# A change to a kernel

A Trainium2 kernel in Tile for eight cores. Each change is traced through the code before it is run; then its result is given, and at the end why.

## The inputs

From the reference program:

~~~python
kernel_name = 'mk_flamingo_gated_d1_seqx_r4_4439c9'
~~~

The reference program's inputs, by name, type and shape, before any split over the cores:

~~~text
x: bfloat16 [4, 512, 512]
ctx_2048: bfloat16 [4, 512, 512]
g_xattn: bfloat16 [1]
g_ffn: bfloat16 [1]
L0_ffn_Wa: bfloat16 [512, 1536]
L0_ffn_Wp: bfloat16 [512, 512]
L0_ffn_w_std: bfloat16 [16]
L0_ffn_w_rec: bfloat16 [16]
~~~

## The kernel

This version passes the check below.

~~~python
import contextlib
import functools
import numpy as np
import ml_dtypes
import concourse.bass as bass
from concourse import mybir
from concourse.libnrt import PhysicalAddress, get_dma_mask_from_physical, logical_to_physical_core_id
ALU = mybir.AluOpType
ACT = mybir.ActivationFunctionType
AX = mybir.AxisListType
BF = mybir.dt.bfloat16
F16 = mybir.dt.float16
F32 = mybir.dt.float32
I32 = mybir.dt.int32
I16 = mybir.dt.int16
POOL = mybir.EngineType.Pool
SP = mybir.EngineType.SP
SUM_LO, SUM_HI = 1e-28, 1e28
RND = float(1.5 * 2**30)
def input_shard_spec():
    return {
        "x": (("core_a", "core_b"), None, None),
        "ctx_2048": (("core_a", "core_b"), "hbm", None),
    }
def _const_table():
    t = np.zeros((128, 512), np.float32)
    p = np.arange(128)
    t[:, 0:128] = np.eye(128)
    t[:, 128:256] = p[:, None] <= p[None, :]
    for h in range(16):
        mine = p // 32 == h % 4
        t[h, 256:384] = mine & (p % 32 < 24)
        t[h, 384:512] = mine & (p % 32 >= 24)
    return t.astype(ml_dtypes.bfloat16)
def _half_table():
    t = np.zeros((2, 16, 10), np.float32)
    for m in range(2):
        for i in range(8):
            t[m, 8 * m + i, i // 4] = 1.0
            t[m, 8 * m + i, 2 + i] = 1.0
    return t.reshape(32, 10).astype(ml_dtypes.bfloat16)
@functools.cache
def _phys(logical, node):
    return logical_to_physical_core_id(logical, node, trn_type="TRN2")
@functools.cache
def _mask(a, b):
    return get_dma_mask_from_physical(a, b)
def _route(arm, r):
    lg = arm.logical
    dst = _phys(lg - lg % 8 + r, arm.node_id_4)
    pa = PhysicalAddress.from_phys(dst)
    m = _mask(arm.pa.phys, dst)
    return dict(pid=pa.pnc, routing_id=pa.rid, dma_engine_mask=m), bin(m).count("1")
def kernel(tc, ins, outs):
    nc = tc.nc
    v, s, g, pe = nc.vector, nc.scalar, nc.gpsimd, nc.tensor
    out = outs[0]
    ctab = nc.inline_tensor(_const_table(), name="ctab")
    htab = nc.inline_tensor(_half_table(), name="htab")
    s.preload_act_table_set("natural_log_exp_and_others")
    h = nc.sync.snap(nc.sync.partition_id() % 2)
    with tc.sbuf_pool(name="sb", bufs=1) as sb, tc.psum_pool(name="ps", bufs=1) as ps:
        def psA(dt=F32, shape=(128, 512)):
            return ps.tile(list(shape), dt, tag="A", bufs=6, name="A")
        def psO(dt, shape):
            return ps.tile(list(shape), dt, tag="O", bufs=2, name="O")
        def T(shape, dt, name):
            return sb.tile(list(shape), dt, name=name)
        wqr = T([128, 2, 4, 256], BF, "wqr")
        xnr = [T([128, 2, 4, 128], BF, f"xnr{a}") for a in range(2)]
        xr = T([128, 2, 2, 256], BF, "xr")
        yr = [T([128, 2, 2, 256], BF, "yrA"), T([128, 2, 2, 128], BF, "yrC"), T([128, 2, 2, 128], BF, "yrD")]
        ev = [T([128, 8, 256], BF, f"ev{t}") for t in range(4)]
        flags = T([1, 8, 32], F32, "flags")
        cb = T([128, 512], BF, "cb")
        hs = T([16, 10], BF, "hs")
        xt = T([128, 2, 512], BF, "xt")
        ct = T([128, 2, 512], BF, "ct")
        wqk = T([128, 4, 2, 192], BF, "wqk")
        wlo = T([128, 4, 2, 64], BF, "wlo")
        wv = T([128, 4, 256], BF, "wv")
        wp = T([128, 4, 256], BF, "wp")
        gg = T([128, 2], BF, "gg")
        wsr = T([16, 2], BF, "wsr")
        c_in = ins["ctx_2048"][0].rearrange("(j p) d -> j p d", p=128)
        x_in = ins["x"][0].rearrange("(a two p) d -> two a p d", two=2, p=128)
        wa_in = ins["L0_ffn_Wa"].rearrange("(k p) c -> p k c", p=128)
        for j in range(2):
            s.dma_start(out=ct[:, j], in_=c_in[j])
        s.dma_start(out=cb[:], in_=ctab[:])
        for a in range(2):
            nc.sync.dma_start(out=xt[:, a], in_=x_in[bass.ds(h, 1), a][0])
        nc.sync.dma_start(out=gg[:, 0:1], in_=ins["g_xattn"][:].unsqueeze(0).to_broadcast([128, 1]))
        nc.sync.dma_start(out=gg[:, 1:2], in_=ins["g_ffn"][:].unsqueeze(0).to_broadcast([128, 1]))
        nc.sync.dma_start(out=wsr[:, 0:1], in_=ins["L0_ffn_w_std"][:].unsqueeze(1))
        nc.sync.dma_start(out=wsr[:, 1:2], in_=ins["L0_ffn_w_rec"][:].unsqueeze(1))
        nc.sync.dma_start(out=hs[:], in_=htab.rearrange("(h p) c -> h p c", h=2)[bass.ds(h, 1)][0])
        for i in range(2):
            nc.sync.dma_start(out=wlo[:, :, i], in_=wa_in[:, :, 1280 + 128 * i:1408 + 128 * i][:, :, bass.ds(h * 64, 64)])
        for i in range(2):
            nc.sync.dma_start(out=wqk[:, :, i], in_=wa_in[:, :, 384 * i:384 * i + 384][:, :, bass.ds(h * 192, 192)])
        nc.sync.dma_start(out=wv[:], in_=wa_in[:, :, 768:1280][:, :, bass.ds(h * 256, 256)])
        ident = cb[:, 0:128]
        cst = T([128, 4], F32, "cst")
        v.memset(cst[:, 1:2], 1e-5)
        VA = T([128, 4, 8, 33], BF, "VA")
        g.memset(VA[:, :, :, 32:33], 1.0)
        tg = T([128, 2], F32, "tg")
        tg1 = T([128, 1], F32, "tg1")
        with tc.collective(
            replica_groups=[list(range(8))], sems=12,
            shared_outs=[wqr[:], flags[:], xr[:], *[t[:] for t in (*xnr, *yr, *ev)]],
        ) as cc:
            def send(parts, engines=(POOL,)):
                for arm in tc.SwitchCoreId(list(engines)):
                    k = arm.logical % 8
                    total = {}
                    for sem, dst, src, r, acq in parts(k & 1, k):
                        kw, inc = _route(arm, r)
                        cc.remote_dma(dst, src, remote_sem=cc.sems[sem], **kw)
                        total.setdefault(sem, [0, acq])[0] += inc
                    for sem, (inc, acq) in total.items():
                        cc.wait_inc(cc.sems[sem], inc, acquire=[acq])
            ms = contextlib.ExitStack()
            ms.enter_context(tc.manual_schedule(engines={mybir.EngineType.DVE, mybir.EngineType.Activation, mybir.EngineType.PE, POOL}))
            am = T([128, 8], BF, "am")
            am1 = T([8, 1], F32, "am1")
            amB = T([8, 128], BF, "amB")
            wq, wdq = (T([128, 4, 2], F32, n) for n in ("wq", "wdq"))
            wh = T([128, 4, 2, 128], F16, "wh")
            wo = T([128, 4, 2, 128], BF, "wo")
            st = T([128, 4, 6], F32, "st")
            mv = T([128, 2, 2], F32, "mv")
            nm = T([128, 2], F32, "nm")
            rs = T([128, 2], F32, "rs")
            xm = T([128, 2, 512], F32, "xm")
            ax, xs, xq, xdq = (T([128, 2, 4], F32, n) for n in ("ax", "xs", "xq", "xdq"))
            xh = T([128, 2, 512], F16, "xh")
            xb = T([128, 2, 512], BF, "xb")
            u16 = T([16, 1], F32, "u16")
            uB = T([16, 128], BF, "uB")
            u8 = T([128, 8], F32, "u8")
            wc = T([16, 2], F32, "wc")
            r16 = T([16, 2, 2], BF, "r16")
            qs = T([128, 2], F32, "qs")
            wh8 = T([128, 4, 2, 8, 32], BF, "wh8")
            df = T([128, 4, 8, 8], F32, "df")
            b4 = lambda ap: ap.rearrange("p (b c) -> p b c", b=4)
            f4 = lambda ap: ap.rearrange("p k j c -> p (k j) c")
            bc = lambda ap: ap.rearrange("p k j -> p (k j)").unsqueeze(2).to_broadcast([128, 4, 128])
            hd = lambda ap: ap.rearrange("p k (h d) -> p k h d", h=8)
            def busy(n):
                scr = psO(F32, (128, 512))
                for _ in range(n):
                    pe.matmul(scr[:], lhsT=ident, rhs=cb[:], start=True, stop=True)
            def rnd(ap):
                w = ap.bitcast(I16)
                v.tensor_scalar(out=w, in0=w, scalar1=RND, scalar2=RND, op0=ALU.add, op1=ALU.subtract)
            def deq_w(eng, e):
                eng.tensor_tensor(out=f4(wo[:, 2 * e:2 * e + 2]), in0=f4(wh[:, 2 * e:2 * e + 2]), in1=bc(wdq[:, 2 * e:2 * e + 2]), op=ALU.mult)
            def deq_x(eng, a):
                eng.tensor_tensor(out=b4(xb[:, a]), in0=b4(xh[:, a]), in1=xdq[:, a].unsqueeze(2).to_broadcast([128, 4, 128]), op=ALU.mult)
            def center(a):
                s.activation(out=xm[:, a], in_=xt[:, a], func=ACT.Identity, bias=nm[:, a:a + 1])
            def rstd(a):
                s.activation(out=rs[:, a:a + 1], in_=mv[:, a, 1:2], func=ACT.Ln, bias=cst[:, 1:2])
                s.activation(out=rs[:, a:a + 1], in_=rs[:, a:a + 1], func=ACT.Exp, scale=-0.5)
            def amax_x(a):
                v.tensor_reduce(out=ax[:, a], in_=b4(xm[:, a]), axis=AX.X, op=ALU.max, apply_absolute_value=True)
            g.tensor_scalar(out=u16[:], in0=wsr[:, 1:2], scalar1=0.1, scalar2=None, op0=ALU.is_gt)
            g.tensor_scalar(out=wc[:], in0=wsr[:], scalar1=1e-8, scalar2=None, op0=ALU.max)
            g.tensor_copy(out=uB[:], in_=u16[:].to_broadcast([16, 128]))
            for i in range(2):
                g.tensor_scalar(out=r16[:, i], in0=hs[:, 0:2], scalar1=wc[:, i:i + 1], scalar2=None, op0=ALU.mult)
            for j in range(2):
                v.tensor_reduce(out=am[:, 4 * j:4 * j + 4], in_=b4(ct[:, j]), axis=AX.X, op=ALU.max, apply_absolute_value=True)
            wT = [psA(BF, (128, 2, 2, 128)) for _ in range(2)]
            for j in range(2):
                for kb in range(4):
                    pe.transpose(wT[kb // 2][:, kb % 2, j], ct[:, j, kb * 128:kb * 128 + 128], ident)
            amT = psA(BF, (8, 128))
            pe.transpose(amT[:], am[:], ident)
            v.bn_stats(out=st[:, 0], in_=xt[:, 0])
            v.tensor_reduce(out=am1[:], in_=amT[:], axis=AX.X, op=ALU.max)
            v.bn_aggr(out=mv[:, 0], in_=st[:, 0])
            v.tensor_copy(out=amB[:], in_=am1[:].to_broadcast([8, 128]))
            v.tensor_scalar(out=nm[:, 0:1], in0=mv[:, 0, 0:1], scalar1=-1.0, scalar2=None, op0=ALU.mult)
            amP = psA(F32, (128, 8))
            pe.matmul(amP[:], lhsT=amB[:], rhs=cb[0:8, 0:8], start=True, stop=True)
            busy(8)
            pu = psO(F32, (128, 8))
            pe.matmul(pu[:], lhsT=uB[:], rhs=hs[:, 2:10], start=True, stop=True)
            psc = psO(F32, (128, 2))
            for i in range(2):
                pe.matmul(psc[:], lhsT=cb[0:16, 256 + 128 * i:384 + 128 * i], rhs=r16[:, i], start=i == 0, stop=i == 1)
            busy(3)
            center(0)
            rstd(0)
            v.bn_stats(out=st[:, 1], in_=xt[:, 1])
            v.tensor_scalar(out=wdq[:].rearrange("p k j -> p j k"), in0=amP[:].rearrange("p (j k) -> p j k", j=2),
                            scalar1=1e-6, scalar2=256.0 / 448.0, op0=ALU.max, op1=ALU.mult)
            v.bn_aggr(out=mv[:, 1], in_=st[:, 1])
            v.reciprocal(out=wq[:], in_=wdq[:])
            v.tensor_scalar(out=nm[:, 1:2], in0=mv[:, 1, 0:1], scalar1=-1.0, scalar2=None, op0=ALU.mult)
            v.tensor_tensor(out=f4(wh[:, 0:2]), in0=f4(wT[0][:]), in1=bc(wq[:, 0:2]), op=ALU.mult)
            for kb in range(2, 4):
                for j in range(2):
                    s.activation(out=wh[:, kb, j], in_=wT[1][:, kb - 2, j], func=ACT.Copy, scale=wq[:, kb, j:j + 1])
            rnd(wh[:, 0:2])
            deq_w(g, 0)
            rnd(wh[:, 2:4])
            s.activation(out=tg[:], in_=gg[:], func=ACT.Exp, scale=2.0)
            for kb in range(2, 4):
                for j in range(2):
                    s.activation(out=wo[:, kb, j], in_=wh[:, kb, j], func=ACT.Copy, scale=wdq[:, kb, j:j + 1])
            s.activation(out=wp[:, 0, 0:1], in_=wdq[:, 0, 0:1], func=ACT.Copy)
            nc.sync.dma_start(out=wp[:], in_=ins["L0_ffn_Wp"].rearrange("(k p) c -> p k c", p=128)[:, :, bass.ds(h * 256, 256)])
            flat = wo[:].rearrange("p k j c -> p (k j c)")
            send(lambda m, k: [(0, wqr[:, m].rearrange("p k c -> p (k c)"), flat, r, wqr[:]) for r in (k ^ 1, k)])
            center(1)
            rstd(1)
            amax_x(0)
            v.tensor_scalar(out=tg[:], in0=tg[:], scalar1=1.0, scalar2=None, op0=ALU.add)
            v.tensor_scalar(out=xs[:, 0], in0=ax[:, 0], scalar1=rs[:, 0:1], scalar2=1e-4, op0=ALU.mult, op1=ALU.max)
            v.reciprocal(out=tg[:], in_=tg[:])
            v.reciprocal(out=xq[:, 0], in_=xs[:, 0])
            v.tensor_scalar(out=tg[:], in0=tg[:], scalar1=-2.0, scalar2=1.0, op0=ALU.mult, op1=ALU.add)
            v.tensor_scalar(out=xq[:, 0], in0=xq[:, 0], scalar1=rs[:, 0:1], scalar2=448.0 / 256.0, op0=ALU.mult, op1=ALU.mult)
            v.tensor_scalar(out=tg1[:], in0=tg[:, 0:1], scalar1=256.0 / 448.0, scalar2=None, op0=ALU.mult)
            v.tensor_tensor(out=b4(xh[:, 0]), in0=b4(xm[:, 0]), in1=xq[:, 0].unsqueeze(2).to_broadcast([128, 4, 128]), op=ALU.mult)
            v.tensor_scalar(out=xdq[:, 0], in0=xs[:, 0], scalar1=tg1[:], scalar2=None, op0=ALU.mult)
            rnd(xh[:, 0])
            deq_x(v, 0)
            amax_x(1)
            v.tensor_scalar(out=xs[:, 1], in0=ax[:, 1], scalar1=rs[:, 1:2], scalar2=1e-4, op0=ALU.mult, op1=ALU.max)
            v.reciprocal(out=xq[:, 1], in_=xs[:, 1])
            v.tensor_scalar(out=xq[:, 1], in0=xq[:, 1], scalar1=rs[:, 1:2], scalar2=448.0 / 256.0, op0=ALU.mult, op1=ALU.mult)
            v.tensor_scalar(out=xdq[:, 1], in0=xs[:, 1], scalar1=tg1[:], scalar2=None, op0=ALU.mult)
            s.activation(out=u8[:], in_=pu[:], func=ACT.Copy)
            s.activation(out=qs[:], in_=psc[:], func=ACT.Copy, scale=float(1 / np.sqrt(32.0)))
            v.tensor_tensor(out=b4(xh[:, 1]), in0=b4(xm[:, 1]), in1=xq[:, 1].unsqueeze(2).to_broadcast([128, 4, 128]), op=ALU.mult)
            ql, kl = hd(wlo[:, :, 0]), hd(wlo[:, :, 1])
            ub = u8[:].unsqueeze(1).unsqueeze(3).to_broadcast([128, 4, 8, 8])
            g.tensor_tensor(out=df[:], in0=kl, in1=ql, op=ALU.subtract)
            g.tensor_copy(out=wh8[:, :, 0, :, 0:24], in_=hd(wqk[:, :, 0]))
            g.tensor_copy(out=wh8[:, :, 1, :, 0:24], in_=hd(wqk[:, :, 1]))
            g.tensor_tensor(out=df[:], in0=df[:], in1=ub, op=ALU.mult)
            for i in (1, 0):
                g.tensor_tensor(out=wh8[:, :, i, :, 24:32], in0=(ql, kl)[i], in1=df[:], op=(ALU.add, ALU.subtract)[i])
            xqT = T([128, 2, 4, 128], BF, "xqT")
            x1 = T([128, 2, 512], BF, "x1")
            xn = T([128, 2, 512], BF, "xn")
            xno = T([128, 2, 4, 128], BF, "xno")
            mv2 = T([128, 2, 2], F32, "mv2")
            rs2 = T([128, 2], F32, "rs2")
            def transposes(src, e):
                pt = psA(BF, (128, 2, 128))
                for kb in range(2):
                    pe.transpose(pt[:, kb], src[:, (2 * e + kb) * 128:(2 * e + kb) * 128 + 128], ident)
                return pt
            p1s = [psA(), psA()]
            def turn1(a):
                pe.matmul(p1s[a][:], lhsT=ident, rhs=xt[:, a], start=True, stop=False)
                for e in range(2):
                    pt = transposes(xb[:, a], e)
                    s.activation(out=xqT[:, a, 2 * e:2 * e + 2], in_=pt[:], func=ACT.Copy)
            def xattn(a):
                for kb in range(4):
                    pe.matmul(p1s[a][:], lhsT=xqT[:, a, kb], rhs=wqr[:, :, kb], start=False, stop=kb == 3)
            def stats2(a):
                v.bn_stats(out=st[:, 2 + a], in_=p1s[a][:])
            def rstd2(a):
                v.bn_aggr(out=mv2[:, a], in_=st[:, 2 + a])
                s.activation(out=rs2[:, a:a + 1], in_=mv2[:, a, 1:2], func=ACT.Ln, bias=cst[:, 1:2])
                s.activation(out=rs2[:, a:a + 1], in_=rs2[:, a:a + 1], func=ACT.Exp, scale=-0.5)
            def norm2(a):
                v.tensor_scalar(out=xn[:, a], in0=p1s[a][:], scalar1=mv2[:, a, 0:1], scalar2=rs2[:, a:a + 1],
                                op0=ALU.subtract, op1=ALU.mult)
            def turn2(a):
                pts = [transposes(xn[:, a], e) for e in range(2)]
                if a == 0:
                    s.activation(out=xno[:, a, 0:2], in_=pts[0][:], func=ACT.Copy)
                else:
                    v.tensor_copy(out=xno[:, a, 0:2], in_=pts[0][:])
                v.tensor_copy(out=xno[:, a, 2:4], in_=pts[1][:])
                fl = lambda ap: ap.rearrange("p k c -> p (k c)")
                send(lambda m, k: [(1 + a, fl(xnr[a][:, m]), fl(xno[:, a]), r, xnr[a][:]) for r in (k ^ 1, k)])
            turn1(0)
            xattn(0)
            busy(4)
            stats2(0)
            rnd(xh[:, 1])
            rstd2(0)
            deq_x(v, 1)
            turn1(1)
            norm2(0)
            turn2(0)
            xattn(1)
            s.activation(out=x1[:, 0], in_=p1s[0][:], func=ACT.Copy)
            busy(1)
            stats2(1)
            rstd2(1)
            KT = T([128, 2, 2, 256], BF, "KT")
            QT = T([128, 2, 2, 256], BF, "QT")
            def proj_qk(a, i, gi, q_act=False):
                pk = psA(F32, (128, 256))
                for kt in range(4):
                    pe.matmul(pk[:], lhsT=wh8[:, kt, i, 4 * gi:4 * gi + 4].rearrange("p h d -> p (h d)"),
                              rhs=xnr[a][:, :, kt], start=kt == 0, stop=kt == 3)
                if i == 1:
                    s.activation(out=KT[:, a, gi], in_=pk[:], func=ACT.Copy)
                elif q_act:
                    s.activation(out=QT[:, a, gi], in_=pk[:], func=ACT.Copy, scale=qs[:, gi:gi + 1])
                else:
                    v.tensor_scalar(out=QT[:, a, gi], in0=pk[:], scalar1=qs[:, gi:gi + 1], scalar2=None, op0=ALU.mult)
            def proj_v(a, j):
                pv = psA(F32, (128, 256))
                for kt in range(4):
                    pe.matmul(pv[:], lhsT=xnr[a][:, j, kt], rhs=wv[:, kt], start=kt == 0, stop=kt == 3)
                v.tensor_scalar(out=VA[:, 2 * a + j, :, 0:32], in0=pv[:].rearrange("p (h d) -> p h d", h=8),
                                scalar1=tg[:, 1:2], scalar2=None, op0=ALU.mult)
            CH = [(0, 1), (2,), (3,)]
            NT = [2, 1, 1]
            yb = [T([128, 2, NT[c], 128], BF, f"yb{c}") for c in range(3)]
            yo = [T([128, NT[c], 2, 128], BF, f"yo{c}") for c in range(3)]
            RL = T([128, 32], F32, "RL")
            rl = [RL[:, a:b].rearrange("p (g t h) -> p g t h", g=2, h=4) for a, b in ((0, 16), (16, 24), (24, 32))]
            def blocks(c):
                col, runs, at = 0, [], {}
                for j in range(CH[c][-1] + 1):
                    t0 = max(j, CH[c][0])
                    runs.append((j, t0, col))
                    for t in range(t0, CH[c][-1] + 1):
                        at[j, t] = col
                        col += 128
                return runs, at, col
            def scores(c, q):
                runs, at, w = blocks(c)
                bank = [psA(), psA()]
                for j, t0, col in runs:
                    n_t = CH[c][-1] + 1 - t0
                    for e in range(2):
                        gi, hh = (2 * q + e) // 4, (2 * q + e) % 4
                        rows = slice(32 * hh, 32 * hh + 32)
                        pe.matmul(bank[e][:, col:col + 128 * n_t], lhsT=KT[rows, j // 2, gi, 128 * (j % 2):128 * (j % 2) + 128],
                                  rhs=QT[rows, t0 // 2, gi, 128 * (t0 % 2):128 * (t0 % 2) + 128 * n_t],
                                  start=True, stop=True, tile_position=(32 * hh, 0))
                Ps = []
                for e in range(2):
                    P = sb.tile([128, 512], BF, tag="P", bufs=24, name="P")
                    s.activation(out=P[:, 0:w], in_=bank[e][:, 0:w], func=ACT.Exp)
                    Ps.append(P)
                return Ps
            def mask(c, P):
                w = blocks(c)[2]
                dg = P[:, 0:w].rearrange("p (b c) -> p b c", c=128)
                dg = dg[:, 0:3:2] if c == 0 else dg[:, w // 128 - 1:w // 128]
                v.tensor_tensor(out=dg, in0=dg, in1=cb[:, 128:256].unsqueeze(1).to_broadcast([128, NT[c], 128]), op=ALU.mult)
            Ob = {}
            def pv(c, n, P):
                gi, hh = n // 4, n % 4
                _, at, _ = blocks(c)
                if hh == 0:
                    Ob[c, gi] = psO(F32, (128, NT[c], 4, 33))
                O = Ob[c, gi]
                for i, t in enumerate(CH[c]):
                    for j in range(t + 1):
                        pe.matmul(O[:, i, hh], lhsT=P[:, at[j, t]:at[j, t] + 128], rhs=VA[:, j, n], start=j == 0, stop=j == t)
                if hh == 3:
                    r = rl[c][:, gi]
                    v.reciprocal(out=r, in_=O[:, :, :, 32])
                    v.tensor_tensor(out=yb[c][:, gi].rearrange("p t (h d) -> p t h d", h=4), in0=O[:, :, :, 0:32],
                                    in1=r.unsqueeze(3).to_broadcast([128, NT[c], 4, 32]), op=ALU.mult)
            def y_out(c, gi):
                py = psO(BF, (128, NT[c], 128))
                for i in range(NT[c]):
                    pe.transpose(py[:, i], yb[c][:, gi, i], ident)
                v.tensor_copy(out=yo[c][:, :, gi], in_=py[:])
            mine = [T([128, 256], BF, f"mine{t}") for t in range(4)]
            def exchange_y(c):
                f = lambda ap: ap.rearrange("p a b -> p (a b)") if NT[c] == 1 else ap.rearrange("p a b -> p (a b)")
                src = yo[c][:].rearrange("p t g c -> p (t g c)")
                send(lambda m, k: [(4 + c, f(yr[c][:, m]), src, r, yr[c][:]) for r in (k ^ 1, k)])
            def project(t):
                c = max(t - 1, 0)
                y = yr[c][:].rearrange("p m a b -> p m (a b)").rearrange("p m (t g c) -> p m t g c", t=NT[c], g=2)
                po = psA(F32, (128, 256))
                for gi in range(4):
                    pe.matmul(po[:], lhsT=y[:, gi // 2, t - CH[c][0], gi % 2], rhs=wp[:, gi], start=gi == 0, stop=gi == 3)
                v.tensor_tensor(out=mine[t][:], in0=po[:], in1=xr[:, t // 2, t % 2], op=ALU.add)
                for arm in tc.SwitchCoreId([POOL, SP]):
                    k = arm.logical % 8
                    kw, _ = _route(arm, 0)
                    cc.remote_dma(ev[t][:, k], mine[t][:], remote_sem=cc.sems[7 + t], **kw)
                    if k == 0:
                        inc = sum(bin(_mask(_phys(arm.logical + r, arm.node_id_4), arm.pa.phys)).count("1") for r in range(8))
                        cc.wait_inc(cc.sems[7 + t], inc, acquire=[ev[t][:]])
                        w = 1 if t < 3 else 2
                        for b in range(0, 4, w):
                            nc.sync.dma_start(out=out[b:b + w, 128 * t:128 * t + 128].rearrange("b p d -> p b d"),
                                              in_=ev[t][:, 2 * b:2 * b + 2 * w].rearrange("p (b m) c -> p b (m c)", m=2))
            def sums_flag():
                ok = T([128, 2, 32], BF, "ok")
                g.tensor_scalar(out=ok[:, 0], in0=RL[:], scalar1=SUM_LO, scalar2=None, op0=ALU.is_ge)
                g.tensor_scalar(out=ok[:, 1], in0=RL[:], scalar1=SUM_HI, scalar2=None, op0=ALU.is_le)
                good = psO(F32, (1, 32))
                for i in range(2):
                    pe.matmul(good[:], lhsT=VA[:, 0, 0, 32:33], rhs=ok[:, i], start=i == 0, stop=i == 1)
                fl = T([1, 32], F32, "fl")
                s.activation(out=fl[:], in_=good[:], func=ACT.Copy)
                inc = cc.remote_dma_broadcast_einops(flags[:], fl[:], remote_sem=cc.sems[11], repeat="R p f -> S p R f")
                cc.wait_inc(cc.sems[11], inc, acquire=[flags[:]])
            def recompute_if_unsafe():
                worst = T([1, 1], I32, "worst")
                v.tensor_reduce(out=worst[:], in_=flags[:].rearrange("p r f -> p (r f)"), axis=AX.X, op=ALU.min)
                n_ok = nc.values_load(worst[0:1, 0:1], min_val=0, max_val=256,
                                      skip_runtime_bounds_check_because="it is a count of at most 256 by construction")
                with tc.If(n_ok < 256):
                    exact_softmax()
            def exact_softmax():
                keep = T([128, 2, 128], F32, "keep")
                kp = psA(BF, (128, 128))
                pe.transpose(kp[:], cb[:, 128:256], ident)
                v.tensor_copy(out=keep[:, 0], in_=kp[:])
                v.tensor_scalar(out=keep[:, 1], in0=kp[:], scalar1=1.0, scalar2=3e38, op0=ALU.subtract, op1=ALU.mult)
                wpf = T([128, 4, 512], BF, "wpf")
                nc.sync.dma_start(out=wpf[:], in_=ins["L0_ffn_Wp"].rearrange("(k p) c -> p k c", p=128))
                yt = T([128, 4, 256], BF, "yt")
                mine_all = T([128, 4, 512], BF, "mine_all")
                every = T([128, 8, 2048], BF, "every")
                QK = T([128, 8, 2, 512], BF, "QK")
                own = T([128, 4], F32, "own")
                for i in range(4):
                    v.tensor_reduce(out=own[:, i:i + 1], in_=ident[:, 32 * i:32 * i + 32], axis=AX.X, op=ALU.max)
                halves = lambda ap: ap.rearrange("p (a c) -> p a c", a=2)
                for n in range(8):
                    v.tensor_scalar(out=halves(QK[:, n, 0]), in0=QT[:, :, n // 4], scalar1=own[:, n % 4:n % 4 + 1], scalar2=None, op0=ALU.mult)
                    v.tensor_copy(out=halves(QK[:, n, 1]), in_=KT[:, :, n // 4])
                qk = T([128, 2, 512], BF, "qk")
                vh = T([128, 4, 33], BF, "vh")
                yh = T([128, 4, 32], BF, "yh")
                Sm = T([128, 512], F32, "Sm")
                mx = T([128, 2], F32, "mx")
                Pt = T([128, 512], BF, "Pt")
                PT = T([128, 4, 128], BF, "PT")
                with tc.For_i(0, 8) as n:
                    v.tensor_copy(out=qk[:].rearrange("p i c -> p (i c)"), in_=QK[:].rearrange("p n i c -> p n (i c)")[:, bass.ds(n, 1)][:, 0])
                    v.tensor_copy(out=vh[:], in_=VA[:, :, bass.ds(n, 1)][:, :, 0])
                    for t in range(4):
                        w = 128 * t + 128
                        S = psA()
                        pe.matmul(S[:, 0:w], lhsT=qk[:, 0, 128 * t:w], rhs=qk[:, 1, 0:w], start=True, stop=True)
                        if t > 0:
                            v.tensor_copy(out=Sm[:, 0:128 * t], in_=S[:, 0:128 * t])
                        v.tensor_tensor(out=Sm[:, 128 * t:w], in0=S[:, 128 * t:w], in1=keep[:, 0], op=ALU.mult)
                        v.tensor_tensor(out=Sm[:, 128 * t:w], in0=Sm[:, 128 * t:w], in1=keep[:, 1], op=ALU.add)
                        v.tensor_reduce(out=mx[:, 0:1], in_=Sm[:, 0:w], axis=AX.X, op=ALU.max)
                        v.tensor_scalar(out=mx[:, 0:1], in0=mx[:, 0:1], scalar1=-1.0, scalar2=None, op0=ALU.mult)
                        s.activation(out=Pt[:, 0:w], in_=Sm[:, 0:w], func=ACT.Exp, bias=mx[:, 0:1])
                        tr = psA(BF, (128, 4, 128))
                        for j in range(t + 1):
                            pe.transpose(tr[:, j], Pt[:, 128 * j:128 * j + 128], ident)
                        v.tensor_copy(out=PT[:, 0:t + 1], in_=tr[:, 0:t + 1])
                        O = psO(F32, (128, 33))
                        for j in range(t + 1):
                            pe.matmul(O[:], lhsT=PT[:, j], rhs=vh[:, j], start=j == 0, stop=j == t)
                        v.reciprocal(out=mx[:, 1:2], in_=O[:, 32:33])
                        v.tensor_scalar(out=yh[:, t], in0=O[:, 0:32], scalar1=mx[:, 1:2], scalar2=None, op0=ALU.mult)
                    v.tensor_copy(out=yt[:].rearrange("p t (n d) -> p t n d", n=8)[:, :, bass.ds(n, 1)][:, :, 0], in_=yh[:])
                for gi in range(2):
                    py = psA(BF, (128, 4, 128))
                    for t in range(4):
                        pe.transpose(py[:, t], yt[:, t, 128 * gi:128 * gi + 128], ident)
                    v.tensor_copy(out=mine_all[:, gi], in_=py[:].rearrange("p t c -> p (t c)"))
                v.tensor_copy(out=mine_all[:, 2:4], in_=x1[:])
                with tc.collective(replica_groups=[list(range(8))], shared_outs=[every[:]], sems=1) as c2:
                    inc = c2.remote_dma_broadcast_einops(every[:], mine_all[:].rearrange("p a b -> p (a b)"),
                                                         remote_sem=c2.sems[0], repeat="R p f -> S p R f")
                    c2.wait_inc(c2.sems[0], inc, acquire=[every[:]])
                eb = T([128, 2, 4, 512], BF, "eb")
                o = T([128, 4, 512], BF, "o")
                with tc.For_i(0, 4) as b:
                    v.tensor_copy(out=eb[:].rearrange("p m a c -> p (m a c)"),
                                  in_=every[:].rearrange("p (b m) f -> p b (m f)", m=2)[:, bass.ds(b, 1)][:, 0])
                    for t in range(4):
                        po = psA()
                        for gi in range(4):
                            pe.matmul(po[:], lhsT=eb[:, gi // 2, gi % 2, 128 * t:128 * t + 128], rhs=wpf[:, gi],
                                      start=gi == 0, stop=gi == 3)
                        v.tensor_tensor(out=o[:, t], in0=po[:], in1=eb[:, t % 2, 2 + t // 2], op=ALU.add)
                    nc.sync.dma_start(out=out[bass.ds(b, 1)][0].rearrange("(t p) d -> p t d", p=128), in_=o[:])
            steps = [(c, q) for c in range(3) for q in range(4)]
            live = {}
            def S(k):
                live[k] = scores(*steps[k])
            def M(k):
                for P in live[k]:
                    mask(steps[k][0], P)
            def PV(k):
                c, q = steps[k]
                for e, P in enumerate(live.pop(k)):
                    pv(c, 2 * q + e, P)
            proj_qk(0, 1, 0)
            proj_qk(0, 0, 0, q_act=True)
            norm2(1)
            proj_qk(0, 1, 1)
            S(0)
            turn2(1)
            S(1)
            proj_qk(0, 0, 1)
            M(0)
            S(2)
            M(1)
            S(3)
            s.activation(out=x1[:, 1], in_=p1s[1][:], func=ACT.Copy)
            send(lambda m, k: [(3, xr[:, a, m], x1[:, a, 256 * (r & 1):256 * (r & 1) + 256], r, xr[:])
                               for a in range(2) for r in (k ^ 1, k)])
            proj_qk(1, 1, 0)
            proj_qk(1, 0, 0)
            proj_v(0, 0)
            S(4)
            M(2)
            proj_v(0, 1)
            PV(0)
            S(5)
            M(3)
            PV(1)
            proj_qk(1, 1, 1)
            proj_qk(1, 0, 1)
            PV(2)
            S(6)
            proj_v(1, 0)
            M(4)
            PV(3)
            S(7)
            M(5)
            y_out(0, 0)
            y_out(0, 1)
            exchange_y(0)
            PV(4)
            S(8)
            M(6)
            proj_v(1, 1)
            PV(5)
            S(9)
            M(7)
            PV(6)
            y_out(1, 0)
            S(10)
            M(8)
            PV(7)
            project(0)
            y_out(1, 1)
            exchange_y(1)
            S(11)
            M(9)
            PV(8)
            project(1)
            PV(9)
            M(10)
            PV(10)
            y_out(2, 0)
            M(11)
            PV(11)
            y_out(2, 1)
            exchange_y(2)
            project(2)
            project(3)
            sums_flag()
            ms.close()
        recompute_if_unsafe()
~~~

## The check

Each version is built for the chip and then run in the instruction-level simulator with its race detector on. The run must end, and the outputs must be finite and agree with the reference within bounds. A version can fail by a data race, a semaphore race, a deadlock, NaN or inf, wrong values, a read of memory that it has not written, or a refusal by the build. The simulator fills memory that was never written with NaN and refuses most reads of bytes that still belong to an earlier tile. Tile gives a tile its slot at its first write; tiles of one tag take their slots in the order in which the code first writes them, while other ready work may be reordered; a deadlock over slots is found when the kernel is built.

## Change 1, to the kernel above

~~~diff
--- before.py
+++ after.py
@@ -276,13 +276,14 @@
             def norm2(a):
                 v.tensor_scalar(out=xn[:, a], in0=p1s[a][:], scalar1=mv2[:, a, 0:1], scalar2=rs2[:, a:a + 1],
                                 op0=ALU.subtract, op1=ALU.mult)
+            pts = {}
             def turn2(a):
-                pts = [transposes(xn[:, a], e) for e in range(2)]
-                if a == 0:
-                    s.activation(out=xno[:, a, 0:2], in_=pts[0][:], func=ACT.Copy)
-                else:
-                    v.tensor_copy(out=xno[:, a, 0:2], in_=pts[0][:])
-                v.tensor_copy(out=xno[:, a, 2:4], in_=pts[1][:])
+                for e in range(2):
+                    pts[a, e] = transposes(xn[:, a], e)
+            def evac2(eng, a, e):
+                dst, src = xno[:, a, 2 * e:2 * e + 2], pts[a, e][:]
+                s.activation(out=dst, in_=src, func=ACT.Copy) if eng == "ACT" else v.tensor_copy(out=dst, in_=src)
+            def exchange_xn(a):
                 fl = lambda ap: ap.rearrange("p k c -> p (k c)")
                 send(lambda m, k: [(1 + a, fl(xnr[a][:, m]), fl(xno[:, a]), r, xnr[a][:]) for r in (k ^ 1, k)])
             turn1(0)
@@ -295,6 +296,9 @@
             turn1(1)
             norm2(0)
             turn2(0)
+            evac2("ACT", 0, 0)
+            evac2("DVE", 0, 1)
+            exchange_xn(0)
             xattn(1)
             s.activation(out=x1[:, 0], in_=p1s[0][:], func=ACT.Copy)
             busy(1)
@@ -302,23 +306,31 @@
             rstd2(1)
             KT = T([128, 2, 2, 256], BF, "KT")
             QT = T([128, 2, 2, 256], BF, "QT")
-            def proj_qk(a, i, gi, q_act=False):
-                pk = psA(F32, (128, 256))
+            bank = {}
+            def proj_qk(a, i, gi):
+                bank["qk", a, i, gi] = pk = psA(F32, (128, 256))
                 for kt in range(4):
                     pe.matmul(pk[:], lhsT=wh8[:, kt, i, 4 * gi:4 * gi + 4].rearrange("p h d -> p (h d)"),
                               rhs=xnr[a][:, :, kt], start=kt == 0, stop=kt == 3)
+            def evac_qk(eng, a, i, gi):
+                pk = bank.pop(("qk", a, i, gi))
                 if i == 1:
-                    s.activation(out=KT[:, a, gi], in_=pk[:], func=ACT.Copy)
-                elif q_act:
-                    s.activation(out=QT[:, a, gi], in_=pk[:], func=ACT.Copy, scale=qs[:, gi:gi + 1])
+                    dst = KT[:, a, gi]
+                    s.activation(out=dst, in_=pk[:], func=ACT.Copy) if eng == "ACT" else v.tensor_copy(out=dst, in_=pk[:])
                 else:
-                    v.tensor_scalar(out=QT[:, a, gi], in0=pk[:], scalar1=qs[:, gi:gi + 1], scalar2=None, op0=ALU.mult)
+                    scaled(eng, QT[:, a, gi], pk[:], qs[:, gi:gi + 1])
+            def scaled(eng, dst, src, by):
+                if eng == "ACT":
+                    s.activation(out=dst, in_=src, func=ACT.Copy, scale=by)
+                else:
+                    v.tensor_scalar(out=dst, in0=src, scalar1=by, scalar2=None, op0=ALU.mult)
             def proj_v(a, j):
-                pv = psA(F32, (128, 256))
+                bank["v", a, j] = pv = psA(F32, (128, 256))
                 for kt in range(4):
                     pe.matmul(pv[:], lhsT=xnr[a][:, j, kt], rhs=wv[:, kt], start=kt == 0, stop=kt == 3)
-                v.tensor_scalar(out=VA[:, 2 * a + j, :, 0:32], in0=pv[:].rearrange("p (h d) -> p h d", h=8),
-                                scalar1=tg[:, 1:2], scalar2=None, op0=ALU.mult)
+            def evac_v(eng, a, j):
+                pv = bank.pop(("v", a, j))
+                scaled(eng, VA[:, 2 * a + j, :, 0:32], pv[:].rearrange("p (h d) -> p h d", h=8), tg[:, 1:2])
             CH = [(0, 1), (2,), (3,)]
             NT = [2, 1, 1]
             yb = [T([128, 2, NT[c], 128], BF, f"yb{c}") for c in range(3)]
@@ -334,48 +346,53 @@
                         at[j, t] = col
                         col += 128
                 return runs, at, col
-            def scores(c, q):
+            steps = [(c, q) for c in range(3) for q in range(4)]
+            probs = {}
+            def scores(k):
+                c, q = steps[k]
                 runs, at, w = blocks(c)
-                bank = [psA(), psA()]
+                bank["s", k] = two = [psA(), psA()]
                 for j, t0, col in runs:
                     n_t = CH[c][-1] + 1 - t0
                     for e in range(2):
                         gi, hh = (2 * q + e) // 4, (2 * q + e) % 4
                         rows = slice(32 * hh, 32 * hh + 32)
-                        pe.matmul(bank[e][:, col:col + 128 * n_t], lhsT=KT[rows, j // 2, gi, 128 * (j % 2):128 * (j % 2) + 128],
+                        pe.matmul(two[e][:, col:col + 128 * n_t], lhsT=KT[rows, j // 2, gi, 128 * (j % 2):128 * (j % 2) + 128],
                                   rhs=QT[rows, t0 // 2, gi, 128 * (t0 % 2):128 * (t0 % 2) + 128 * n_t],
                                   start=True, stop=True, tile_position=(32 * hh, 0))
-                Ps = []
-                for e in range(2):
-                    P = sb.tile([128, 512], BF, tag="P", bufs=24, name="P")
-                    s.activation(out=P[:, 0:w], in_=bank[e][:, 0:w], func=ACT.Exp)
-                    Ps.append(P)
-                return Ps
-            def mask(c, P):
+            def expo(k, e):
+                w = blocks(steps[k][0])[2]
+                probs[k, e] = P = sb.tile([128, 512], BF, tag="P", bufs=24, name="P")
+                s.activation(out=P[:, 0:w], in_=bank["s", k][e][:, 0:w], func=ACT.Exp)
+            def mask(k, e):
+                c, P = steps[k][0], probs[k, e]
                 w = blocks(c)[2]
                 dg = P[:, 0:w].rearrange("p (b c) -> p b c", c=128)
                 dg = dg[:, 0:3:2] if c == 0 else dg[:, w // 128 - 1:w // 128]
                 v.tensor_tensor(out=dg, in0=dg, in1=cb[:, 128:256].unsqueeze(1).to_broadcast([128, NT[c], 128]), op=ALU.mult)
-            Ob = {}
-            def pv(c, n, P):
+            def pv(k, e):
+                c, q = steps[k]
+                n, P = 2 * q + e, probs.pop((k, e))
                 gi, hh = n // 4, n % 4
-                _, at, _ = blocks(c)
-                if hh == 0:
-                    Ob[c, gi] = psO(F32, (128, NT[c], 4, 33))
-                O = Ob[c, gi]
+                at = blocks(c)[1]
+                if ("o", c, gi) not in bank:
+                    bank["o", c, gi] = psO(F32, (128, NT[c], 4, 33))
+                O = bank["o", c, gi]
                 for i, t in enumerate(CH[c]):
                     for j in range(t + 1):
                         pe.matmul(O[:, i, hh], lhsT=P[:, at[j, t]:at[j, t] + 128], rhs=VA[:, j, n], start=j == 0, stop=j == t)
-                if hh == 3:
-                    r = rl[c][:, gi]
-                    v.reciprocal(out=r, in_=O[:, :, :, 32])
-                    v.tensor_tensor(out=yb[c][:, gi].rearrange("p t (h d) -> p t h d", h=4), in0=O[:, :, :, 0:32],
-                                    in1=r.unsqueeze(3).to_broadcast([128, NT[c], 4, 32]), op=ALU.mult)
-            def y_out(c, gi):
-                py = psO(BF, (128, NT[c], 128))
+            def inverse(c, gi):
+                v.reciprocal(out=rl[c][:, gi], in_=bank["o", c, gi][:, :, :, 32])
+            def normalize(c, gi):
+                v.tensor_tensor(out=yb[c][:, gi].rearrange("p t (h d) -> p t h d", h=4), in0=bank["o", c, gi][:, :, :, 0:32],
+                                in1=rl[c][:, gi].unsqueeze(3).to_broadcast([128, NT[c], 4, 32]), op=ALU.mult)
+            def turn_y(c, gi):
+                bank["y", c, gi] = py = psO(BF, (128, NT[c], 128))
                 for i in range(NT[c]):
                     pe.transpose(py[:, i], yb[c][:, gi, i], ident)
-                v.tensor_copy(out=yo[c][:, :, gi], in_=py[:])
+            def y_out(eng, c, gi):
+                src = bank["y", c, gi][:]
+                s.activation(out=yo[c][:, :, gi], in_=src, func=ACT.Copy) if eng == "ACT" else v.tensor_copy(out=yo[c][:, :, gi], in_=src)
             mine = [T([128, 256], BF, f"mine{t}") for t in range(4)]
             def exchange_y(c):
                 f = lambda ap: ap.rearrange("p a b -> p (a b)") if NT[c] == 1 else ap.rearrange("p a b -> p (a b)")
@@ -384,10 +401,12 @@
             def project(t):
                 c = max(t - 1, 0)
                 y = yr[c][:].rearrange("p m a b -> p m (a b)").rearrange("p m (t g c) -> p m t g c", t=NT[c], g=2)
-                po = psA(F32, (128, 256))
+                bank["po", t] = po = psA(F32, (128, 256))
                 for gi in range(4):
                     pe.matmul(po[:], lhsT=y[:, gi // 2, t - CH[c][0], gi % 2], rhs=wp[:, gi], start=gi == 0, stop=gi == 3)
-                v.tensor_tensor(out=mine[t][:], in0=po[:], in1=xr[:, t // 2, t % 2], op=ALU.add)
+            def residual(t):
+                v.tensor_tensor(out=mine[t][:], in0=bank.pop(("po", t))[:], in1=xr[:, t // 2, t % 2], op=ALU.add)
+            def gather(t):
                 for arm in tc.SwitchCoreId([POOL, SP]):
                     k = arm.logical % 8
                     kw, _ = _route(arm, 0)
@@ -489,83 +508,163 @@
                                       start=gi == 0, stop=gi == 3)
                         v.tensor_tensor(out=o[:, t], in0=po[:], in1=eb[:, t % 2, 2 + t // 2], op=ALU.add)
                     nc.sync.dma_start(out=out[bass.ds(b, 1)][0].rearrange("(t p) d -> p t d", p=128), in_=o[:])
-            steps = [(c, q) for c in range(3) for q in range(4)]
-            live = {}
-            def S(k):
-                live[k] = scores(*steps[k])
-            def M(k):
-                for P in live[k]:
-                    mask(steps[k][0], P)
-            def PV(k):
-                c, q = steps[k]
-                for e, P in enumerate(live.pop(k)):
-                    pv(c, 2 * q + e, P)
+            def exchange_x1():
+                send(lambda m, k: [(3, xr[:, a, m], x1[:, a, 256 * (r & 1):256 * (r & 1) + 256], r, xr[:])
+                                   for a in range(2) for r in (k ^ 1, k)])
+            norm2(1)
+            proj_qk(0, 0, 1)
             proj_qk(0, 1, 0)
-            proj_qk(0, 0, 0, q_act=True)
-            norm2(1)
+            evac_qk("ACT", 0, 0, 1)
             proj_qk(0, 1, 1)
-            S(0)
+            s.activation(out=x1[:, 1], in_=p1s[1][:], func=ACT.Copy)
+            proj_qk(0, 0, 0)
+            evac_qk("DVE", 0, 1, 0)
+            evac_qk("ACT", 0, 1, 1)
+            exchange_x1()
             turn2(1)
-            S(1)
-            proj_qk(0, 0, 1)
-            M(0)
-            S(2)
-            M(1)
-            S(3)
-            s.activation(out=x1[:, 1], in_=p1s[1][:], func=ACT.Copy)
-            send(lambda m, k: [(3, xr[:, a, m], x1[:, a, 256 * (r & 1):256 * (r & 1) + 256], r, xr[:])
-                               for a in range(2) for r in (k ^ 1, k)])
+            evac_qk("DVE", 0, 0, 0)
+            scores(2)
+            evac2("ACT", 1, 1)
+            evac2("DVE", 1, 0)
+            proj_v(0, 0)
+            expo(2, 1)
+            exchange_xn(1)
+            scores(1)
+            expo(2, 0)
+            mask(2, 1)
+            proj_v(0, 1)
+            evac_v("DVE", 0, 0)
+            expo(1, 1)
+            mask(2, 0)
+            scores(0)
+            expo(1, 0)
+            mask(1, 1)
+            scores(3)
+            evac_v("DVE", 0, 1)
+            expo(0, 0)
+            proj_qk(1, 0, 0)
+            mask(1, 0)
+            expo(3, 1)
+            mask(0, 0)
+            pv(1, 1)
+            pv(2, 1)
+            expo(3, 0)
+            proj_qk(1, 1, 1)
+            evac_qk("DVE", 1, 0, 0)
+            expo(0, 1)
+            mask(3, 1)
+            pv(0, 0)
+            mask(3, 0)
+            proj_qk(1, 0, 1)
+            evac_qk("ACT", 1, 1, 1)
+            mask(0, 1)
+            pv(3, 1)
+            pv(0, 1)
+            pv(3, 0)
+            evac_qk("ACT", 1, 0, 1)
+            pv(2, 0)
+            pv(1, 0)
+            proj_v(1, 0)
+            inverse(0, 1)
+            inverse(0, 0)
+            normalize(0, 1)
+            scores(6)
+            normalize(0, 0)
+            turn_y(0, 1)
+            evac_v("DVE", 1, 0)
+            scores(10)
+            expo(6, 0)
+            y_out("DVE", 0, 1)
+            expo(6, 1)
+            turn_y(0, 0)
+            mask(6, 0)
+            scores(7)
+            expo(10, 0)
+            y_out("DVE", 0, 0)
+            pv(6, 0)
+            mask(6, 1)
+            proj_v(1, 1)
+            exchange_y(0)
+            expo(7, 1)
+            mask(10, 0)
+            pv(6, 1)
+            expo(7, 0)
+            scores(11)
+            evac_v("DVE", 1, 1)
+            expo(10, 1)
             proj_qk(1, 1, 0)
-            proj_qk(1, 0, 0)
-            proj_v(0, 0)
-            S(4)
-            M(2)
-            proj_v(0, 1)
-            PV(0)
-            S(5)
-            M(3)
-            PV(1)
-            proj_qk(1, 1, 1)
-            proj_qk(1, 0, 1)
-            PV(2)
-            S(6)
-            proj_v(1, 0)
-            M(4)
-            PV(3)
-            S(7)
-            M(5)
-            y_out(0, 0)
-            y_out(0, 1)
-            exchange_y(0)
-            PV(4)
-            S(8)
-            M(6)
-            proj_v(1, 1)
-            PV(5)
-            S(9)
-            M(7)
-            PV(6)
-            y_out(1, 0)
-            S(10)
-            M(8)
-            PV(7)
+            mask(7, 1)
+            mask(7, 0)
+            expo(11, 0)
+            project(1)
+            mask(10, 1)
+            evac_qk("DVE", 1, 1, 0)
+            expo(11, 1)
+            mask(11, 0)
+            pv(10, 1)
+            scores(5)
+            residual(1)
+            scores(4)
+            mask(11, 1)
+            expo(5, 1)
+            gather(1)
+            pv(10, 0)
+            pv(11, 1)
+            expo(4, 1)
+            pv(11, 0)
+            pv(7, 0)
+            mask(5, 1)
+            scores(9)
+            inverse(2, 1)
+            expo(4, 0)
+            normalize(2, 1)
             project(0)
-            y_out(1, 1)
+            mask(4, 1)
+            expo(5, 0)
+            mask(4, 0)
+            expo(9, 1)
+            pv(4, 1)
+            mask(5, 0)
+            pv(7, 1)
+            turn_y(2, 1)
+            residual(0)
+            scores(8)
+            expo(9, 0)
+            mask(9, 1)
+            y_out("DVE", 2, 1)
+            gather(0)
+            pv(5, 0)
+            pv(5, 1)
+            inverse(1, 1)
+            pv(9, 1)
+            expo(8, 0)
+            normalize(1, 1)
+            pv(4, 0)
+            mask(9, 0)
+            inverse(1, 0)
+            turn_y(1, 1)
+            expo(8, 1)
+            pv(9, 0)
+            normalize(1, 0)
+            mask(8, 0)
+            turn_y(1, 0)
+            y_out("ACT", 1, 1)
+            mask(8, 1)
+            y_out("DVE", 1, 0)
+            pv(8, 0)
+            pv(8, 1)
             exchange_y(1)
-            S(11)
-            M(9)
-            PV(8)
-            project(1)
-            PV(9)
-            M(10)
-            PV(10)
-            y_out(2, 0)
-            M(11)
-            PV(11)
-            y_out(2, 1)
+            inverse(2, 0)
+            normalize(2, 0)
+            turn_y(2, 0)
+            y_out("DVE", 2, 0)
+            project(2)
             exchange_y(2)
-            project(2)
+            residual(2)
             project(3)
+            gather(2)
+            residual(3)
+            gather(3)
             sums_flag()
             ms.close()
         recompute_if_unsafe()
~~~

### Trace

1. Hunks in order.
   - `turn2` splits into `transposes` (tag A), `evac2`, `exchange_xn`; `xno` slices and sems 1 and 2 are unchanged.
   - Calls for half 0 are spelled out.
   - `proj_qk`/`proj_v` split from `evac_qk`/`evac_v`; these touch tag A, KT, QT, VA.
   - `scores` splits into `scores`/`expo`; `mask` and `pv` become per head; `inverse`, `normalize`, `turn_y`, `y_out` are separated (tag O, bufs=2).
   - `project` splits into `project`/`residual`/`gather` (tag A, sems 7 to 10).
   - The tail's call order is replaced by a long interleaved list.

2. New names. `scaled` is defined after `evac_qk` but before any call of it, so the lookup works. `pts`, `bank` and `probs` are filled before they are read: `evac2("ACT", 1, 1)` follows `turn2(1)`, and `evac_qk("ACT", 0, 0, 1)` follows `proj_qk(0, 0, 1)`. The operands are the old kinds: ACT or DVE reading PSUM and writing bf16 SBUF. Legal.

3. Do KT and QT exist before each `scores`? `scores(2)` is step (0,2), heads 4 and 5, gi=1. It reads KT[:,0,1] and QT[:,0,1], written by `evac_qk("ACT", 0, 1, 1)` and `evac_qk("ACT", 0, 0, 1)`, both earlier. `scores(1)` needs gi=0, written by the two DVE evacuations above it. `scores(6)` and `scores(10)` need a=1, gi=1, both evacuated on ACT before. `scores(5)` and `scores(4)` need KT[:,1,0] from `evac_qk("DVE", 1, 1, 0)` and QT[:,1,0] from `evac_qk("DVE", 1, 0, 0)`. All are written first.

4. Is every P masked before its `pv`? First: `mask(1,1)` precedes `pv(1,1)`. Middle: `mask(10,1)` precedes `pv(10,1)`, `mask(4,1)` precedes `pv(4,1)`. Last: `mask(8,1)` precedes `pv(8,1)`. VA blocks 0 and 1 precede `pv(1,1)`; blocks 2 and 3 precede `pv(10,1)`. `pv(6,0)` is c=1, t=2, and reads VA blocks 0 to 2; `evac_v("DVE", 1, 0)` is earlier. Good.

5. Accumulation groups. Heads now arrive out of order in one O bank, each with `start=j == 0`, which clears the bank's bits. The Trainium skill's PSUM page says that this harms only a group still open. Inside `pv` each (i, hh) group runs j=0..t with nothing between its matmuls on PE, so no open group is cleared. Finished columns keep their data.

6. Tag A, six slots. At `turn2(1)` the earlier projections have been evacuated by preceding lines, so two transposes fit. At `scores(1)`: s2 (2), v00, s1 (2), making 5. At `scores(3)`: v01, s0 (2), s3 (2), making 5. At `scores(10)`: s6 (2), s10 (2), making 4. At `scores(9)`: one of s5, one of s4, s9 (2), making 4. Each slot is released by lines earlier in the list, so tag A never blocks.

7. Tag O, two slots, from the first trips. `pv(1,1)` is head 3, opening o(0,0); `pv(2,1)` is head 5, opening o(0,1). All eight c=0 `pv` calls come before `inverse(0, 1)`. `normalize(0,1)` and `normalize(0,0)` release both, so `turn_y(0, 1)` gets a slot. `turn_y(0, 0)` takes the other. `y_out("DVE", 0, 1)` and `y_out("DVE", 0, 0)` release them before `pv(6, 0)`.

8. Tag O, middle. `pv(6, 0)`: `steps[6]` is (1,2), n=4, gi=1, so it opens o(1,1). `pv(10, 1)`: (2,2), n=5, opens o(2,1); both slots are held. `pv(10,0)`, `pv(11,1)`, `pv(11,0)` complete o(2,1); `inverse(2, 1)` and `normalize(2, 1)` release it. `pv(4, 1)`: (1,0), n=1, gi=0, opens o(1,0) in that slot. `pv(7, 1)` adds head 7, the last, to o(1,1). Held now: o(1,1) and o(1,0).

9. The next line, `turn_y(2, 1)`, calls `psO(BF, (128, NT[c], 128))`, and `pe.transpose` is its first write: a third tile of a two-slot tag. Which slot frees, and when? o(1,0) still lacks heads 0, 2 and 3: `pv(5, 0)`, `pv(5, 1)` and `pv(4, 0)` stand later on PE than this transpose. o(1,1) has all its heads, but its readers `inverse(1, 1)` and `normalize(1, 1)` stand later in the list.

10. Can DVE reach `inverse(1, 1)`? DVE's order from there is: `mask(5, 0)`, `residual(0)`, `mask(9, 1)`, `y_out("DVE", 2, 1)`, `inverse(1, 1)`, `normalize(1, 1)`. `y_out("DVE", 2, 1)` reads the bank that `turn_y(2, 1)` writes. So the transpose waits for `normalize(1, 1)`, which waits behind `y_out` on DVE, which waits for the transpose.

11. Could Tile move `inverse(1, 1)` ahead of that `y_out`? Both are inside `tc.manual_schedule(engines={...DVE, ...Activation, ...PE, POOL})`, entered into `ms` and closed only by `ms.close()`. The block names DVE and PE and carries no order except the code's, so on its face it holds those engines to the written order. With free reordering the head could slip past; its name and engine set speak against that.

12. Could the slot come from elsewhere? `psc`, `pu` and the `busy` tiles finished long before; y(0,0) and y(0,1) were released in step 7. Tag O has `bufs=2`, and six tag A banks plus two tag O banks fill all eight. No spare slot exists.

13. Remaining places. `project(1)` and `project(0)` use c=0, after `exchange_y(0)`. `project(2)` uses yr[1], after `exchange_y(1)`; `project(3)` uses yr[2], after `exchange_y(2)`. `residual(t)` precedes `gather(t)` each time. `exchange_x1` follows both writes of x1. The sums in RL are complete before `sums_flag`. Nothing else stands out.

14. Forecast: the single fault found is the cycle over tag O at `turn_y(2, 1)`, between PE and DVE. It is certain under the pinned order and would be found when slots are assigned at build. The remaining doubt is whether the builder would reorder DVE inside the block.

Verdict before the run: it deadlocks (chance of passing: 7 in 100).

### Result

The version deadlocked.

~~~text
concourse.bass_interp.DeadlockException: Deadlock detected!
Tile O_10204 (needed by I-10205, InstMatmult from kernel.py::392) is waiting for a slot of tag 'O' (without tag= or offset=, a tile's tag is its name) of pool 'ps' (bufs=2); all of that tag's slots are held by O_10196, O_7708.
If the tiles on a line above must be live at the same time, raise bufs= for their tag or give some of them another tag.
Core 0, ins I-10209, InstMatmult from kernel.py::360 deadlocked waiting for instruction I-10205, InstMatmult from kernel.py::392 to start in instruction I-10209
Core 0, ins I-10210, InstMatmult from kernel.py::360 deadlocked waiting for instruction I-10209, InstMatmult from kernel.py::360 to start in instruction I-10210
Core 0, ins I-10211, InstMatmult from kernel.py::360 deadlocked waiting for instruction I-10210, InstMatmult from kernel.py::360 to start in instruction I-10211
Core 0, ins I-10213, InstMatmult from kernel.py::360 deadlocked waiting for instruction I-10209, Inst
~~~

## Trying a fix

Steps 9 and 10 found it. O_10204, needed by the line 392 transpose, is the tile of `turn_y(2, 1)`; O_7708 and O_10196 are o(1,1) and o(1,0); line 360 is `scores(8)`, queued behind. `inverse(1, 1)` and `normalize(1, 1)` must precede `y_out("DVE", 2, 1)` on DVE. The message is cut.

~~~diff
--- before.py
+++ after.py
@@ -627,4 +627,6 @@
             mask(5, 0)
             pv(7, 1)
+            inverse(1, 1)
+            normalize(1, 1)
             turn_y(2, 1)
             residual(0)
@@ -636,8 +638,6 @@
             pv(5, 0)
             pv(5, 1)
-            inverse(1, 1)
             pv(9, 1)
             expo(8, 0)
-            normalize(1, 1)
             pv(4, 0)
             mask(9, 0)
~~~

After `pv(7, 1)` o(1,1) is complete, so the moved lines free its slot for `turn_y(2, 1)`. `y_out("DVE", 2, 1)` then frees one for `pv(9, 1)`. `turn_y(1, 1)` waits for `normalize(1, 0)`, and `turn_y(1, 0)` for the ACT `y_out`; neither release needs later PE work. The passing kernel already waits this way: `busy(3)` follows `pu` and `psc`. Tag A keeps its counts. A hidden second fault in the long list is the remaining risk. Chance of passing: 89 in 100.

The patched version passed the check.

The run confirms that freeing o(1,1) before `turn_y(2, 1)` ends the deadlock and that no second fault stops the check; the patched version was not run on a chip. The patch cures the fault. It gives up `residual(0)` and `mask(9, 1)` ahead of the normalization on DVE. Placing both moved lines between `mask(9, 1)` and `y_out("DVE", 2, 1)` would also break the cycle, though no run tested that.

## Why change 1 failed

The rule, from code and message: in a hand-ordered block, a slot must be freed by lines that do not wait on its next tenant. Before the change, each chunk's heads came in order, `pv` normalized its bank at `hh == 3`, and `y_out` held both the transposes and the copy that emptied them. So every release of an `O` tile in the attention steps stood ahead of the next tenant's first write.

On a chip. The build stops while the instructions are being ordered, so no program exists and nothing reaches a chip.

The trace in hindsight. The forecast of the verdict was right. Steps 8 to 10 decided it: two held banks, a third tenant, and the DVE order that closes the cycle. Step 6 is false in "the earlier projections have been evacuated by preceding lines": `evac_qk("DVE", 0, 0, 0)` follows `turn2(1)`, so one projection bank plus two transposes are live, three of six. Its count at `scores(1)` is one too high: `expo(2, 1)` stands earlier, so one of s2, v00 and s1 (2) make 4. The counts of 5, 4 and 4 at `scores(3)`, `scores(10)` and `scores(9)` hold on recount, and tag A does not block. Step 11 left open whether the block pins DVE. The deadlock fits the written order, and so does the pass of the patched version, which only moves two DVE lines. No second fault showed.

To carry over. When a hand-written schedule interleaves several open accumulators and transposes on one small tag, count the live tiles at each first write, and check that neither the lines freeing a slot nor the work they need sits, on any engine, behind the first write or a reader of the tile waiting for it.
